# A change to a kernel

A Trainium2 kernel in raw Bass. Each change is traced through the code before it is run; then its result is given, and at the end why.

## The inputs

From the reference program:

~~~python
kernel_name = 'mk_seq_postln_d1_jaxref_r8_d150b4'
~~~

The reference program's inputs, by name, type and shape:

~~~text
L0_attn_x: float32 [16, 512, 128]
L0_attn_gamma: float32 [128]
L0_attn_w_q: float32 [128, 128]
L0_attn_w_kv: float32 [128, 256]
L0_attn_w_out: float32 [128, 128]
L0_ffn_w1_w: float32 [512, 128]
L0_ffn_w1_s: float32 [512]
L0_ffn_w2_w: float32 [512, 128]
L0_ffn_w2_s: float32 [512]
L0_ffn_h1_w: float32 [512, 512]
L0_ffn_h1_s: float32 [512]
L0_ffn_h2_w: float32 [512, 512]
L0_ffn_h2_s: float32 [512]
L0_ffn_w3_w: float32 [128, 512]
L0_ffn_w3_s: float32 [128]
~~~

## The kernel

This version passes the check below. Parts that the changes do not touch are left out, as marked.

~~~python
from contextlib import ExitStack
import concourse.bass as bass
from concourse import mybir
F32 = mybir.dt.float32
F32R = mybir.dt.float32r
ALU = mybir.AluOpType
ACT = mybir.ActivationFunctionType
AX = mybir.AxisListType
P = 128
H, DH = 8, 16
MAIN, PROD8, ONE, LIN = 128, 128, 136, 137
FEAT, DUP, HEAD = 153, 153, 160
SIG, DEN = 16, 17
VS = DH + 1
KV = P + H * VS
REST = FEAT - MAIN
LN_EPS, DEN_EPS, NORM_EPS = 1e-5, 1e-5, 1e-12
FRONT, MIDDLE, FFN, TAIL = range(4)
RING = (
    ("stateT", MIDDLE, 0), ("restT", MIDDLE, 1), ("xT", FRONT, 2), ("acc0", MIDDLE, 0), ("acc1", MIDDLE, 1),
    ("kv0", FRONT, 3), ("kv1", FRONT, 2), ("kv2", FRONT, 3), ("kv3", FRONT, 2), ("qT", FRONT, 0), ("out", MIDDLE, 1),
    ("sq0", FRONT, 2), ("sq1", FRONT, 1), ("rest0", FRONT, 3), ("sq2", FRONT, 0), ("sq3", FRONT, 2), ("sq4", FRONT, 1),
    ("rest1", FRONT, 3), ("sq5", FRONT, 0), ("sq6", FRONT, 2), ("state", FRONT, 1), ("sq7", FRONT, 3))
FPS = (
    ("a0", FFN, 0), ("b0", FFN, 1), ("a1", FFN, 2), ("b1", FFN, 3), ("a2", FFN, 0), ("b2", FFN, 1), ("a3", FFN, 2),
    ("b3", FFN, 3), ("yT", TAIL, 0), ("two0", FFN, 1), ("two1", FFN, 2), ("two2", FFN, 3), ("two3", FFN, 0),
    ("three0", FFN, 1), ("three1", FFN, 3), ("three2", FFN, 2), ("x1T", MIDDLE, 0), ("three3", FFN, 1), ("y", FFN, 3))
def is_positive(count):
    return not isinstance(count, int) or count > 0
def bank_of(table, what):
    return next(b for w, _, b in table if w == what)
def writes_before(table, batches, t, what, bank=None):
    if not isinstance(t, int):
        full = max(stage for _, stage, _ in table)
        per_step = sum(bank in (None, b) for _, _, b in table)
        return per_step * (t - full) + writes_before(table, batches, full, what, bank)
    at = [w for w, _, _ in table].index(what)
    return sum(bank in (None, b) and (step < t or n < at) and 0 <= step - stage < batches
               for step in range(t + 1) for n, (_, stage, b) in enumerate(table))
def build(nc, x, w_q, w_kv, w_out, w1t, w2t, h1t, h2t, w3t, scales, consts, sel_d, out):
    B, N, D = x.shape
    HID = w1t.shape[1]
    NT = N // P
    KT = HID // P
    assert D == P and H * DH == P and NT == 4 and KT == 4 and B % 2 == 0
    x_d = x.rearrange("b (p j) d -> b p j d", j=NT)
    out_d = out.rearrange("b (p j) d -> b p j d", j=NT)
    with ExitStack() as ctx:
        def sb(name, shape, dt=F32):
            return ctx.enter_context(nc.sbuf_tensor(name, shape, dt))
        def sem(name):
            return ctx.enter_context(nc.semaphore(name))
        ring = ctx.enter_context(nc.psum_tensor("ring", [P, 4, 512], F32))
        fps = ctx.enter_context(nc.psum_tensor("fps", [P, 4, 512], F32))
# ... lines 55 to 61 left out
        ident = const[:, 0:P]
# ... lines 63 to 65 left out
        sel_raw = sb("sel_raw", [P, 5 * P])
        sel = sb("sel", [P, 5 * P], F32R)
        neg_half = const_cols[:, 0:NT]
# ... lines 69 to 74 left out
        WN = oh2 + KT * HID
        LOADS = (2, 1, 1, 1)
        w_parts = ((0, o3), (o3, oh1), (oh1, oh2), (oh2, WN))
        half = KT * HID // 2
        CHECKS = ((0, o3, 0), (o3, oh1, 1), (oh1, oh1 + half, 2), (oh1 + half, oh2, 2), (oh2, oh2 + half, 3),
                  (oh2 + half, WN, 3))
        w_hi = sb("w_hi", [P, WN], F32R)
        w_raw = sb("w_raw", [P, WN])
        x_b = [sb(f"x_b{p}", [P, NT, D]) for p in range(2)]
        sq = sb("sq", [P, NT, D])
        ss = sb("ss", [P, NT])
        ssc = sb("ssc", [P, NT])
        rn = sb("rn", [P, NT])
        xn = sb("xn", [P, NT, D])
        xnT_hi = sb("xnT_hi", [P, N], F32R)
        xnT_lo = sb("xnT_lo", [P, N], F32R)
        v_one = sb("v_one", [P, NT, H, 2 * DH])
        phi_k = sb("phi_k", [P, NT, H, HEAD])
        k_half = sb("k_half", [P, 2, H])
        k_mid = sb("k_mid", [P, 2, H, DH])
        qT = [sb(f"qT{g}", [P, N], F32R) for g in range(2)]
        phiT = sb("phiT", [P, H, N])
        restq = [sb(f"restq{g}", [P, N]) for g in range(2)]
# ... lines 98 to 122 left out
        zrstd = sb("zrstd", [P, NT])
        table_use = sb("table_use", [P, 1])
        lo_sums = sb("lo_sums", [P, len(CHECKS)])
        lo_sum = sb("lo_sum", [1, 1])
        consts_loaded, scales_loaded, sel_loaded = sem("consts_loaded"), sem("scales_loaded"), sem("sel_loaded")
        sel_ready = sem("sel_ready")
        qkv_w_loaded, w_out_loaded = sem("qkv_w_loaded"), sem("w_out_loaded")
        ffn_w_loaded = [sem(f"ffn_w_loaded{n}") for n in range(4)]
        x_loaded = [sem(f"x_loaded{p}") for p in range(2)]
        stored = sem("stored")
        consts_set = sem("consts_set")
        qkv_w_ready = sem("qkv_w_ready")
        w_hi_ready = [sem(f"w_hi_ready{part}") for part in range(4)]
        lo_sums_ready, lo_sums_added, lo_sum_ready = (sem(n) for n in ("lo_sums_ready", "lo_sums_added", "lo_sum_ready"))
        sq_ready, ss_ready, ssc_ready, rn_ready, xn_ready = (
            sem(n) for n in ("sq_ready", "ss_ready", "ssc_ready", "rn_ready", "xn_ready"))
        x_hi_ready, q_hi_ready, q_lo_ready = sem("x_hi_ready"), sem("q_hi_ready"), sem("q_lo_ready")
        ring_full = sem("ring_full")
        ring_free = [sem(f"ring_free{b}") for b in range(4)]
# ... lines 142 to 155 left out
        block = ctx.enter_context(nc.Block())
        def peeled(step, t):
            step(t, t % 2, *(0 <= t - stage < B for stage in range(4)))
        def steps_from_2(eng, step):
            peeled(step, 2)
            with eng.Fori(0, B // 2 - 2) as r:
                for half in range(2):
                    step(2 * r + 3 + half, (1 + half) % 2, True, True, True, True)
            for t in range(B - 1, B + 3):
                peeled(step, t)
        def written(table, t, what):
            return writes_before(table, B, t, what) + 1
        def read(table, t, what):
            return writes_before(table, B, t, what, bank_of(table, what)) + 1
        def is_step(t, n):
            return isinstance(t, int) and t == n
        def round_weights(eng, ops, part):
            a, b = w_parts[part]
            eng.wait_ge(ffn_w_loaded[part], 16 * LOADS[part])
            for c in range(a, b, N):
                op = ops.tensor_copy(w_hi[:, c:c + N], w_raw[:, c:c + N])
            op.then_inc(w_hi_ready[part], 1)
        def products(eng, j):
            base = phi_k[:, j, :, LIN:LIN + DH]
            part, (hs, hn), (es, en) = base.ap[0], base.ap[1], base.ap[2]
            fixed = bass.AP(base.tensor, base.offset, [part, [hs, hn], [0, 7], [es, en]])
            moved = bass.AP(base.tensor, base.offset + es, [part, [hs, hn], [1, 7], [es, en]])
            out = phi_k[:, j, :, DH:MAIN].rearrange("p h (s e) -> p h s e", e=DH)
            return eng.tensor_tensor(out, fixed, moved, ALU.mult)
        @block.sync
        def _(sp):
            sp.dma_start(x_b[0][:, :, :], x_d[0]).then_inc(x_loaded[0], 16)
            sp.dma_start(w_qkv_raw[:, 0:2 * P], w_kv).then_inc(qkv_w_loaded, 16)
            sp.dma_start(w_qkv_raw[:, 2 * P:], w_q).then_inc(qkv_w_loaded, 16)
            def load_ffn_weights(part, *weights):
                for o, w in weights:
                    k, n = w.shape[0] // P, w.shape[1]
                    sp.dma_start(w_raw[:, o:o + k * n].rearrange("p (k n) -> p k n", k=k),
                                 w.rearrange("(k p) n -> p k n", p=P)).then_inc(ffn_w_loaded[part], 16)
            def step(t, par, front, middle, ffn, tail):
                if front and not is_step(t, B - 1):
                    if middle:
                        sp.wait_ge(ring_free[bank_of(RING, "out")], read(RING, t, "out"))
                    sp.dma_start(x_b[1 - par][:, :, :],
                                 x_d[bass.ds(t + 1, 1)].rearrange("b p j d -> (b p) j d")
                                 ).then_inc(x_loaded[1 - par], 16)
                if tail:
                    sp.wait_ge(out_ready, t - 2)
                    sp.dma_start(out_d[bass.ds(t - 3, 1)].rearrange("b p j d -> (b p) j d"), o_b[:, :, :])\
                        .then_inc(stored, 16)
            load_ffn_weights(0, (o1, w1t), (o2, w2t))
            load_ffn_weights(1, (o3, w3t))
            sp.dma_start(sel_raw[:, :], sel_d).then_inc(sel_loaded, 16)
            peeled(step, 0)
            load_ffn_weights(2, (oh1, h1t))
            load_ffn_weights(3, (oh2, h2t))
            sp.dma_start(w_o[:, :], w_out).then_inc(w_out_loaded, 16)
            peeled(step, 1)
            steps_from_2(sp, step)
            sp.wait_ge(stored, 16 * B)
        @block.tensor
        def _(pe):
            def bank_wait(table, free, t, what):
                before = read(table, t, what) - 1
                if is_positive(before):
                    pe.wait_ge(free[bank_of(table, what)], before)
            def transpose_x(t):
                pe.wait_ge(xn_ready, t + 1)
                bank_wait(RING, ring_free, t, "xT")
                for j in range(NT):
                    mm = nc.tensor.transpose(ring[:, bank_of(RING, "xT"), j * P:(j + 1) * P], xn[:, j, :], ident)
                mm.then_inc(ring_full, 1)
                if is_step(t, 0):
                    keep_busy(256)
                    keep_busy(256)
            def project_kv(t, j):
                if j == 0:
                    pe.wait_ge(ring_free[bank_of(RING, "xT")], read(RING, t, "xT"))
                    if is_step(t, 0):
                        pe.wait_ge(qkv_w_ready, 7)
                bank_wait(RING, ring_free, t, f"kv{j}")
                for n, (x_part, w_part) in enumerate(((xnT_hi, w_qkv_hi), (xnT_hi, w_qkv_lo), (xnT_lo, w_qkv_hi))):
                    mm = nc.tensor.matmul(ring[:, bank_of(RING, f"kv{j}"), 0:KV], x_part[:, j * P:(j + 1) * P],
                                          w_part[:, 0:KV], start=(n == 0), stop=(n == 2))
                mm.then_inc(ring_full, 1)
            def project_q(t):
                bank_wait(RING, ring_free, t, "qT")
                for n, (x_part, w_part) in enumerate(((xnT_hi, w_qkv_hi), (xnT_hi, w_qkv_lo), (xnT_lo, w_qkv_hi))):
                    mm = nc.tensor.matmul(ring[:, bank_of(RING, "qT"), :], w_part[:, KV:], x_part[:, :],
                                          start=(n == 0), stop=(n == 2))
                mm.then_inc(ring_full, 1)
            def wait_q_lo(t, g):
                if g == 0:
                    pe.wait_ge(q_lo_ready, t + 1)
                else:
                    pe.wait_ge(ring_free[bank_of(RING, "qT")], read(RING, t, "qT"))
            def sums_of_q(t, f):
                g, l = f // 4, f % 4
                if f == 0 and is_step(t, 0):
                    pe.wait_ge(sel_ready, 1)
                if l == 0:
                    wait_q_lo(t, g)
                bank_wait(RING, ring_free, t, f"sq{f}")
                nc.tensor.matmul(ring[:, bank_of(RING, f"sq{f}"), :], sel[:, l * P:(l + 1) * P], qT[g][:, :],
                                 start=True, stop=True).then_inc(ring_full, 1)
            def rest_of_q(t, g):
                wait_q_lo(t, g)
                bank_wait(RING, ring_free, t, f"rest{g}")
                nc.tensor.matmul(ring[:, bank_of(RING, f"rest{g}"), :], sel[:, 4 * P:5 * P], qT[g][:, :],
                                 start=True, stop=True).then_inc(ring_full, 1)
            def state(t):
                bank = bank_of(RING, "state")
                bank_wait(RING, ring_free, t, "state")
                for g in range(2):
                    for j in range(NT):
# ... lines 271 to 273 left out
                        for hh in range(4):
                            mm = nc.tensor.matmul(ring[32 * hh:32 * hh + 32, bank, g * FEAT:(g + 1) * FEAT],
                                                  v_one[:, j, 4 * g + hh, :], phi_k[:, j, 4 * g + hh, 0:FEAT],
                                                  start=(j == 0 and g == 0), stop=(j == NT - 1),
                                                  skip_group_check=True)
                mm.then_inc(ring_full, 1)
            def transpose_state(t):
                pe.wait_ge(ring_free[bank_of(RING, "state")], read(RING, t - 1, "state"))
                bank_wait(RING, ring_free, t, "stateT")
                for g in range(2):
                    mm = nc.tensor.transpose(ring[:, bank_of(RING, "stateT"), g * P:(g + 1) * P],
                                             st[:, g, 0:MAIN], ident)
                mm.then_inc(ring_full, 1)
            def transpose_rest(t):
                pe.wait_ge(st_rest_ready, t)
                bank_wait(RING, ring_free, t, "restT")
                nc.tensor.transpose(ring[:, bank_of(RING, "restT"), 0:P],
                                    st_rest[:, :, :, :].rearrange("p g j f -> p (g j f)"), ident).then_inc(ring_full, 1)
            def apply_main(t):
                pe.wait_ge(ring_free[bank_of(RING, "stateT")], read(RING, t, "stateT"))
                for g in range(2):
                    bank_wait(RING, ring_free, t, f"acc{g}")
                for g in range(2):
                    for hh in range(4):
                        f = 4 * (hh // 2) + 2 * g + hh % 2
                        if (g, hh) == (1, 3):
                            pe.wait_ge(ring_free[bank_of(RING, "restT")], read(RING, t, "restT"))
                        nc.tensor.matmul(ring[32 * hh:32 * hh + 32, bank_of(RING, f"acc{g}"), :],
                                         w_main[:, g * P + 32 * hh:g * P + 32 * hh + 32], phiT[:, f, :],
                                         start=True, stop=False)
            def apply_rest(t):
                for g in range(2):
                    rows = slice(64 * g, 64 * g + 64)
                    for q in range(2):
                        heads = slice(64 * q, 64 * q + 64)
                        mm = nc.tensor.matmul(ring[heads, bank_of(RING, f"acc{g}"), :], w_rest[rows, heads],
                                              restq[q][rows, :], start=False, stop=True)
                    mm.then_inc(ring_full, 1)
            def project_out(t):
                pe.wait_ge(att_ready, t)
                bank_wait(RING, ring_free, t, "out")
                for j in range(NT):
                    mm = nc.tensor.matmul(ring[:, bank_of(RING, "out"), j * P:(j + 1) * P],
                                          att[:, j * P:(j + 1) * P], w_o[:, :], start=True, stop=True)
                mm.then_inc(ring_full, 1)
            def transpose_x1(t, par):
                pe.wait_ge(x1_ready, t)
                bank_wait(FPS, f_free, t, "x1T")
                for j in range(NT):
                    mm = nc.tensor.transpose(fps[:, bank_of(FPS, "x1T"), j * P:(j + 1) * P], x1[par][:, j, :], ident)
                mm.then_inc(f_full, 1)
            def product(bank, o, hi, lo, start, stop, in_full, wait_lo=None):
                w = w_raw if in_full else w_hi
                if in_full:
                    hi, lo = hi.bitcast(F32), lo.bitcast(F32)
                nc.tensor.matmul(fps[:, bank, :], w[:, o:o + P], hi, start=start, stop=False)
                if wait_lo is not None:
                    pe.wait_ge(*wait_lo)
                return nc.tensor.matmul(fps[:, bank, :], w[:, o:o + P], lo, start=False, stop=stop)
            def layer1(t, m, in_full):
                for what, o in ((f"a{m}", o1), (f"b{m}", o2)):
                    bank_wait(FPS, f_free, t, what)
                    if what == "a0":
                        pe.wait_ge(f_free[bank_of(FPS, "x1T")], read(FPS, t - 1, "x1T"))
                    product(bank_of(FPS, what), o + m * P, x1T[0][:, :], x1T[1][:, :], True, True, in_full)\
                        .then_inc(f_full, 1)
            def hidden(t, what, o, wide, src, made_by, m, tiles, in_full):
                for k in tiles:
# ... lines 342 to 347 left out
                    elif m == 0:
                        pe.wait_ge(gelu_hi_ready, 2 * KT * (t - 2) + KT * ("two", "three").index(made_by) + k + 1)
                        wait_lo = f_free[bank_of(FPS, f"{made_by}{k}")], read(FPS, t, f"{made_by}{k}")
                    mm = product(bank_of(FPS, what), o + k * wide + m * P, hid[src][0][:, k, :],
                                 hid[src][1][:, k, :], k == 0, k == KT - 1, in_full, wait_lo)
                    if k == KT - 1:
                        mm.then_inc(f_full, 1)
            def layer2(t, m, tiles, in_full):
                hidden(t, f"two{m}", oh1, HID, 0, None, m, tiles, in_full)
            def layer3(t, m, tiles, in_full):
                hidden(t, f"three{m}", oh2, HID, 1, "two", m, tiles, in_full)
            def layer4(t, tiles, in_full):
                hidden(t, "y", o3, D, 0, "three", 0, tiles, in_full)
            def transpose_y(t):
                pe.wait_ge(f_free[bank_of(FPS, "y")], read(FPS, t - 1, "y"))
                bank_wait(FPS, f_free, t, "yT")
                for j in range(NT):
                    mm = nc.tensor.transpose(fps[:, bank_of(FPS, "yT"), j * P:(j + 1) * P], yT[:, j * P:(j + 1) * P],
                                             ident)
                mm.then_inc(f_full, 1)
            def steps_with(in_full):
                def step(t, par, front, middle, ffn, tail):
# ... lines 370 to 383 left out
                            sums_of_q(1, f)
                        rest_of_q(1, 1)
                        sums_of_q(1, 5)
                        sums_of_q(1, 6)
                        state(1)
                        sums_of_q(1, 7)
                    if middle:
                        transpose_state(t)
                        transpose_rest(t)
                    if front:
                        transpose_x(t)
                    if ffn:
                        layer1(t, 2, in_full)
                        layer1(t, 3, in_full)
                    if middle:
                        apply_main(t)
                        apply_rest(t)
                    if tail:
                        transpose_y(t)
# ... lines 403 to 405 left out
                    if ffn:
                        layer2(t, 0, (0, 1, 2), in_full)
                    if front:
                        project_kv(t, 2)
                        project_kv(t, 3)
                    if ffn:
                        layer2(t, 1, (0, 1, 2), in_full)
                        layer2(t, 0, (3,), in_full)
                        layer2(t, 1, (3,), in_full)
                    if front:
                        project_q(t)
                    if ffn:
                        layer2(t, 2, (0, 1, 2), in_full)
                    if middle:
                        project_out(t)
                    if ffn:
                        layer2(t, 2, (3,), in_full)
                        layer2(t, 3, (0, 1, 2, 3), in_full)
                    if front:
# ... lines 425 to 467 left out
            def keep_busy(columns):
                ones = v_one[:, :, :, :].rearrange("p j h e -> p (j h e)")
                nc.tensor.matmul(fps[:, 0, 0:columns], ones[:, 0:P], ones[:, 0:columns], start=True, stop=True)
# ... lines 471 to 474 left out
            def second_step():
                transpose_state(1)
                transpose_rest(1)
                transpose_x(1)
                apply_main(1)
                apply_rest(1)
                for j in range(NT):
                    project_kv(1, j)
                project_q(1)
                pe.wait_ge(w_out_loaded, 16)
                project_out(1)
                pe.wait_ge(lo_sums_ready, len(CHECKS))
                nc.tensor.matmul(fps[0:1, 3, 0:len(CHECKS)], half_c, lo_sums[:, :], start=True, stop=True)\
                    .then_inc(lo_sums_added, 1)
# ... lines 489 to 497 left out
        def _(act):
            def square(t, par):
                act.wait_ge(x_loaded[par], 8 * (t + 2 - par))
                if is_positive(t):
                    act.wait_ge(ss_ready, t)
                nc.scalar.activation(sq[:, :, :], x_b[par][:, :, :], ACT.Square).then_inc(sq_ready, 1)
            def ring_copy(t, what, out, in_, scale=1.0, last=True):
                act.wait_ge(ring_full, written(RING, t, what))
                op = nc.scalar.activation(out, in_, ACT.Copy, scale=scale)
                if last:
                    op.then_inc(ring_free[bank_of(RING, what)], 1)
            def x_hi(t):
                act.wait_ge(ring_full, written(RING, t, "xT"))
                nc.scalar.activation(xnT_hi[:, :], ring[:, bank_of(RING, "xT"), :], ACT.Copy).then_inc(x_hi_ready, 1)
            def copy_kv(t, j):
                bank = ring[:, bank_of(RING, f"kv{j}"), :]
                k = bank[:, 0:P].rearrange("p (h e) -> p h e", e=DH)
                v = bank[:, P:KV].rearrange("p (h e) -> p h e", e=VS)
                ring_copy(t, f"kv{j}", phi_k[:, j, :, LIN:LIN + DH], k, last=False)
                ring_copy(t, f"kv{j}", phi_k[:, j, :, DUP:HEAD], k[:, :, 0:HEAD - DUP], last=False)
                ring_copy(t, f"kv{j}", v_one[:, j, :, 0:VS], v)
            def copy_q(t):
                act.wait_ge(ring_full, written(RING, t, "qT"))
                bank = ring[:, bank_of(RING, "qT"), :]
                nc.scalar.activation(qT[0][0:64, :], bank[0:64, :], ACT.Copy).then_inc(q_hi_ready, 1)
                nc.scalar.activation(qT[1][64:P, :], bank[64:P, :], ACT.Copy).then_inc(q_hi_ready, 1)
            def square_sums(t, *tiles):
                for f in tiles:
                    act.wait_ge(ring_full, written(RING, t, f"sq{f}"))
                    bank = bank_of(RING, f"sq{f}")
                    nc.scalar.activation(phiT[:, f, :], ring[:, bank, :], ACT.Square).then_inc(ring_free[bank], 1)
            def square_rest(t, g):
                bank = bank_of(RING, f"rest{g}")
                act.wait_ge(ring_full, written(RING, t, f"rest{g}"))
                nc.scalar.activation(restq[g][:, :], ring[:, bank, :], ACT.Square, bias=shift_c)\
                    .then_inc(ring_free[bank], 1)
            def x1_hi(t):
                act.wait_ge(f_full, written(FPS, t, "x1T"))
                nc.scalar.activation(x1T[0][:, :], fps[:, bank_of(FPS, "x1T"), :], ACT.Copy).then_inc(x1hi_ready, 1)
            def weights_low_bits(n):
                a, b, part = CHECKS[n]
                act.wait_ge(ffn_w_loaded[part], 16 * LOADS[part])
                if n > 0:
                    act.wait_ge(lo_sums_ready, n)
                unused = hid[1][1][:, :, :].rearrange("p k n -> p (k n)")
                low = w_raw[:, a:b].bitcast(mybir.dt.uint16).rearrange("p (n two) -> p n two", two=2)[:, :, 0]
                nc.scalar.activation(unused[:, 0:b - a], low, ACT.Copy, accum_out=lo_sums[:, n:n + 1])\
                    .then_inc(lo_sums_ready, 1)
            def state_copy(t):
                ring_copy(t, "state", st[:, :, :].rearrange("p g f -> p (g f)"),
                          ring[:, bank_of(RING, "state"), 0:2 * FEAT])
            def load_table(function, source=half_c):
                nc.scalar.activation(table_use[:, :], source, function)
            def silu(t, m):
                act.wait_ge(f_full, written(FPS, t, f"a{m}"))
                if m >= 2:
                    act.wait_ge(f_free[bank_of(FPS, f"b{m - 2}")], read(FPS, t, f"b{m - 2}"))
                nc.scalar.activation(gate[:, m % 2, :], fps[:, bank_of(FPS, f"a{m}"), :], ACT.Silu,
                                     scale=s1_c[:, m:m + 1]).then_inc(f_free[bank_of(FPS, f"a{m}")], 1)
            def gate_hi(t, m):
                act.wait_ge(f_free[bank_of(FPS, f"b{m}")], read(FPS, t, f"b{m}"))
                nc.scalar.activation(hid[0][0][:, m, :], h32[:, m, :], ACT.Copy).then_inc(hi_ready, 1)
            def gelu(t, layer, m):
                what = f"{('two', 'three')[layer]}{m}"
                act.wait_ge(f_full, written(FPS, t, what))
                scale = (hs1_c, hs2_c)[layer][:, m:m + 1]
                bank = bank_of(FPS, what)
                nc.scalar.activation(hid[1 - layer][0][:, m, :], fps[:, bank, :], ACT.Gelu, scale=scale)\
                    .then_inc(gelu_hi_ready, 1)
                nc.scalar.activation(fps[:, bank, :], fps[:, bank, :], ACT.Gelu, scale=scale)\
                    .then_inc(gelu_ready, 1)
            def copy_y(t):
                act.wait_ge(f_full, written(FPS, t, "y"))
                nc.scalar.activation(yT[:, :], fps[:, bank_of(FPS, "y"), :], ACT.Copy, scale=s3_c)\
                    .then_inc(f_free[bank_of(FPS, "y")], 1)
            def step(t, par, front, middle, ffn, tail):
# ... lines 574 to 586 left out
                if ffn and not is_step(t, 2):
                    silu(t, 0)
                if middle:
                    square_sums(t - 1, 7)
                if ffn and not is_step(t, 2):
                    silu(t, 1)
                if middle:
                    ring_copy(t, "stateT", w_main[:, :], ring[:, bank_of(RING, "stateT"), 0:2 * P], half_c)
                    ring_copy(t, "restT", w_rest[:, :], ring[:, bank_of(RING, "restT"), 0:P])
                if front:
                    x_hi(t)
                if is_step(t, 0):
                    act.wait_ge(sel_loaded, 16)
                    nc.scalar.activation(sel[:, :], sel_raw[:, :], ACT.Copy).then_inc(sel_ready, 1)
                if is_step(t, 1):
                    weights_low_bits(3)
                    weights_low_bits(4)
                if ffn:
                    gate_hi(t, 0)
                    silu(t, 2)
                    gate_hi(t, 1)
                    silu(t, 3)
                    gate_hi(t, 2)
                    gate_hi(t, 3)
                if front:
                    copy_kv(t, 0)
                    copy_kv(t, 1)
                if ffn:
                    load_table(ACT.Gelu)
                if front:
                    copy_kv(t, 2)
                if is_step(t, 0):
                    copy_q(t)
                if front:
                    copy_kv(t, 3)
                if is_step(t, 1):
                    weights_low_bits(5)
                if ffn:
                    gelu(t, 0, 0)
                    gelu(t, 0, 1)
                if front and not is_step(t, 0):
                    copy_q(t)
                if ffn:
                    gelu(t, 0, 2)
                    gelu(t, 0, 3)
# ... lines 632 to 660 left out
                if front and not is_step(t, 0) and not is_step(t, 1):
                    square_sums(t, 6)
                if middle:
                    load_table(ACT.Silu)
            act.dma_start(col[:, :], scales).then_inc(scales_loaded, 16)
            act.dma_start(const[:, :], consts).then_inc(consts_loaded, 16)
            act.wait_ge(consts_set, 1)
            load_table(ACT.Square, v_one[:, 0, 0, 0:1])
            square(0, 0)
            weights_low_bits(0)
            act.wait_ge(consts_loaded, 16)
            peeled(step, 0)
            peeled(step, 1)
            act.wait_ge(scales_loaded, 16)
            steps_from_2(act, step)
        @block.vector
        def _(dve):
            def sum_squares(t):
                dve.wait_ge(sq_ready, t + 1)
                nc.vector.tensor_reduce(ss[:, :], sq[:, :, :], AX.X, ALU.add).then_inc(ss_ready, 1)
                dve.wait_ge(ss_ready, t + 1)
                if is_positive(t):
                    dve.wait_ge(rn_ready, t)
                nc.vector.tensor_scalar(ssc[:, :], ss[:, :], NORM_EPS ** 2, 1.0 / D, ALU.max, ALU.mult)\
                    .then_inc(ssc_ready, 1)
            def phi_k_main(t, j):
                dve.wait_ge(ring_free[bank_of(RING, f"kv{j}")], read(RING, t, f"kv{j}"))
                products(nc.vector, j).then_inc(phi_k_ready, 1)
            def x_lo(t):
                bank = bank_of(RING, "xT")
                dve.wait_ge(x_hi_ready, t + 1)
                nc.vector.tensor_tensor(xnT_lo[:, :], ring[:, bank, :], xnT_hi[:, :].bitcast(F32), ALU.subtract)\
                    .then_inc(ring_free[bank], 1)
            def q_lo(t):
                bank = bank_of(RING, "qT")
                dve.wait_ge(q_hi_ready, 2 * t + 1)
                nc.vector.tensor_tensor(qT[0][64:P, :], ring[0:64, bank, :], qT[0][0:64, :].bitcast(F32), ALU.subtract)\
                    .then_inc(q_lo_ready, 1)
                dve.wait_ge(q_hi_ready, 2 * t + 2)
                nc.vector.tensor_tensor(qT[1][0:64, :], ring[64:P, bank, :], qT[1][64:P, :].bitcast(F32),
                                        ALU.subtract).then_inc(ring_free[bank], 1)
            def normalise(t):
                for g in range(2):
                    bank = bank_of(RING, f"acc{g}")
                    dve.wait_ge(ring_full, written(RING, t, f"acc{g}"))
                    nc.vector.transpose(num_tok[:, g * N:(g + 1) * N], ring[:, bank, :]).then_inc(ring_free[bank], 1)
                num = num_tok.rearrange("p (g b e) -> p g b e", g=2, e=32)
                for g in range(2):
                    dve.wait_ge(ring_free[bank_of(RING, f"acc{g}")], read(RING, t, f"acc{g}"))
                nc.vector.tensor_scalar(den[:, :, :], num[:, :, :, DEN], DEN_EPS, None, ALU.max).then_inc(den_ready, 1)
                dve.wait_ge(den_ready, t)
                nc.vector.reciprocal(rden[:, :, :], den[:, :, :]).then_inc(rden_ready, 1)
# ... lines 713 to 718 left out
            def norm_scale(n, sm, mv2, rs, s_mv, s_rs, dst, ready):
                dve.wait_ge(s_mv, n + 1)
                dve.wait_ge(s_rs, n + 1)
                for j in range(NT):
                    op = nc.vector.tensor_scalar(dst[:, j, :], sm[:, j, :], mv2[:, j, 0:1], rs[:, j:j + 1],
                                                 ALU.subtract, ALU.mult)
                op.then_inc(ready, 1)
# ... lines 726 to 757 left out
            def x1_lo(t):
                bank = bank_of(FPS, "x1T")
                dve.wait_ge(x1hi_ready, t)
                nc.vector.tensor_tensor(x1T[1][:, :], fps[:, bank, :], x1T[0][:, :].bitcast(F32),
                                        ALU.subtract).then_inc(f_free[bank], 1)
            def gate_mult(t, m):
                a, b = f"a{m}", f"b{m}"
                dve.wait_ge(f_full, written(FPS, t, b))
                dve.wait_ge(f_free[bank_of(FPS, a)], read(FPS, t, a))
                nc.vector.scalar_tensor_tensor(out=h32[:, m, :], in0=fps[:, bank_of(FPS, b), :],
                                               scalar=s2_c[:, m:m + 1], in1=gate[:, m % 2, :], op0=ALU.mult,
                                               op1=ALU.mult).then_inc(f_free[bank_of(FPS, b)], 1)
            def gate_lo(t, m):
                dve.wait_ge(hi_ready, KT * (t - 2) + m + 1)
                nc.vector.tensor_tensor(hid[0][1][:, m, :], h32[:, m, :], hid[0][0][:, m, :].bitcast(F32),
                                        ALU.subtract).then_inc(split_ready, 1)
            def gelu_tile(t, layer, m):
                bank = bank_of(FPS, f"{('two', 'three')[layer]}{m}")
                hi, lo = hid[1 - layer][0][:, m, :], hid[1 - layer][1][:, m, :]
                dve.wait_ge(gelu_ready, 2 * KT * (t - 2) + KT * layer + m + 1)
                nc.vector.tensor_tensor(lo, fps[:, bank, :], hi.bitcast(F32), ALU.subtract)\
                    .then_inc(f_free[bank], 1)
# ... lines 780 to 833 left out
                    norm_scale(t - 3, z, zmv, zrstd, zmv_ready, zrstd_ready, o_b, out_ready)
            def square_sums(t, f):
                bank = bank_of(RING, f"sq{f}")
                dve.wait_ge(ring_full, written(RING, t, f"sq{f}"))
                nc.vector.tensor_copy(phiT[:, f, :], ring[:, bank, :]).then_inc(sum_copied, 1)
                dve.wait_ge(sum_copied, 1)
                nc.vector.tensor_tensor(phiT[:, f, :], phiT[:, f, :], ring[:, bank, :], ALU.mult)\
                    .then_inc(ring_free[bank], 1)
            def first_step():
                x_lo(0)
                phi_k_main(0, 0)
                phi_k_main(0, 1)
                q_lo(0)
                phi_k_main(0, 2)
                phi_k_main(0, 3)
                sum_squares(1)
                square_sums(0, 6)
            def second_step():
                round_weights(dve, nc.vector, 0)
                round_weights(dve, nc.vector, 1)
                round_weights(dve, nc.vector, 2)
                x_lo(1)
                round_weights(dve, nc.vector, 3)
                normalise(1)
                phi_k_main(1, 0)
                sum_x1(1, 0)
                dve.wait_ge(lo_sums_added, 1)
                nc.vector.tensor_reduce(lo_sum[:, :], fps[0:1, 3, 0:len(CHECKS)], AX.X, ALU.add)\
                    .then_inc(lo_sum_ready, 1)
                norm_scale(0, x1p, mv, rstd, mv_ready, rstd_ready, x1[0], x1_ready)
                q_lo(1)
                x1_lo(1)
                phi_k_main(1, 1)
                phi_k_main(1, 2)
                phi_k_main(1, 3)
                sum_squares(2)
# ... lines 870 to 872 left out
            w_v = w_qkv[:, P:KV].rearrange("p (h e) -> p h e", e=VS)
            nc.vector.tensor_scalar(w_qkv[:, 0:P], w_qkv_raw[:, 0:P], gam_c, None, ALU.mult).then_inc(qkv_w_ready, 1)
            nc.vector.tensor_scalar(w_v[:, :, 0:DH], w_qkv_raw[:, P:2 * P].rearrange("p (h e) -> p h e", e=DH), gam_c,
                                    None, ALU.mult).then_inc(qkv_w_ready, 1)
            nc.vector.tensor_scalar(w_qkv[:, KV:], w_qkv_raw[:, 2 * P:], gam_c, DH ** -0.5, ALU.mult, ALU.mult)\
                .then_inc(qkv_w_ready, 1)
            dve.wait_ge(qkv_w_ready, 3)
            nc.vector.tensor_reduce(w_sum[:, :], w_qkv[:, 0:P].rearrange("p (h e) -> p h e", e=DH), AX.X, ALU.add)\
                .then_inc(qkv_w_ready, 1)
            dve.wait_ge(qkv_w_ready, 4)
            nc.vector.tensor_scalar(w_v[:, :, SIG], w_sum[:, :], 0.5, None, ALU.mult).then_inc(qkv_w_ready, 1)
            dve.wait_ge(qkv_w_ready, 5)
            nc.vector.tensor_copy(w_qkv_hi[:, :], w_qkv[:, :]).then_inc(qkv_w_ready, 1)
            dve.wait_ge(qkv_w_ready, 6)
            nc.vector.tensor_tensor(w_qkv_lo[:, :], w_qkv[:, :], w_qkv_hi[:, :].bitcast(F32), ALU.subtract)\
                .then_inc(qkv_w_ready, 1)
            first_step()
            second_step()
            steps_from_2(dve, step)
        @block.gpsimd
        def _(pool):
            def normed_x(t, par):
                pool.wait_ge(ssc_ready, t + 1)
                nc.gpsimd.tensor_tensor(rn[:, :], ssc[:, :], neg_half, ALU.pow).then_inc(rn_ready, 1)
                pool.wait_ge(rn_ready, t + 1)
                if is_positive(t):
                    pool.wait_ge(ring_full, written(RING, t - 1, "xT"))
                nc.gpsimd.tensor_tensor(xn[:, :, :], x_b[par][:, :, :],
                                        rn[:, :].unsqueeze(2).to_broadcast([P, NT, D]), ALU.mult)\
                    .then_inc(xn_ready, 1)
            def k_small(t, pair):
                j0 = 2 * pair
                for j in (j0, j0 + 1):
                    pool.wait_ge(ring_free[bank_of(RING, f"kv{j}")], read(RING, t, f"kv{j}"))
                if is_positive(2 * t + pair):
                    pool.wait_ge(k_small_ready, 2 * t + pair)
                k = phi_k[:, j0:j0 + 2, :, LIN:LIN + DH]
                half_sum, ones = (v_one[:, j0:j0 + 2, :, n] for n in (SIG, DEN))
                nc.gpsimd.tensor_tensor(k_half[:, :, :], half_sum, neg_half[:, 0:2].unsqueeze(2).to_broadcast([P, 2, H]),
                                        ALU.subtract).then_inc(k_half_ready, 1)
                nc.gpsimd.tensor_tensor(phi_k[:, j0:j0 + 2, :, ONE], ones, half_sum, ALU.subtract)
                pool.wait_ge(k_half_ready, 2 * t + pair + 1)
                nc.gpsimd.tensor_tensor(k_mid[:, :, :, :], k, k_half[:, :, :].unsqueeze(3).to_broadcast([P, 2, H, DH]),
                                        ALU.subtract).then_inc(k_mid_ready, 1)
                nc.gpsimd.tensor_tensor(phi_k[:, j0:j0 + 2, :, PROD8:PROD8 + 8], k[:, :, :, 0:8], k[:, :, :, 8:16],
                                        ALU.mult)
                pool.wait_ge(k_mid_ready, 2 * t + pair + 1)
                nc.gpsimd.tensor_tensor(phi_k[:, j0:j0 + 2, :, 0:DH], k, k_mid[:, :, :, :], ALU.mult)\
                    .then_inc(k_small_ready, 1)
            def spread_rest(t):
                pool.wait_ge(ring_free[bank_of(RING, "state")], read(RING, t - 1, "state"))
                nc.gpsimd.tensor_tensor(st_rest[:, :, :, 0:REST],
                                        st[:, :, MAIN:FEAT].unsqueeze(2).to_broadcast([P, 2, 2, REST]),
                                        mask_rest.unsqueeze(1).to_broadcast([P, 2, 2, REST]), ALU.mult)\
                    .then_inc(st_rest_ready, 1)
            def inv_std(n, var_ready, var, rs, rs_ready):
                pool.wait_ge(var_ready, n + 1)
                nc.gpsimd.tensor_tensor(rs[:, :], var[:, :], neg_half[:, :], ALU.pow).then_inc(rs_ready, 1)
            def step(t, par, front, middle, ffn, tail):
                if middle:
                    spread_rest(t)
# ... lines 934 to 937 left out
                if front:
                    k_small(t, 1)
                if middle:
                    inv_std(t - 1, veps_ready, veps, rstd, rstd_ready)
                if front and not is_step(t, B - 1):
                    normed_x(t + 1, 1 - par)
            nc.gpsimd.memset(v_one[:, :, :, :], 1.0)
            nc.gpsimd.memset(st_rest[:, :, :, :], 0.0).then_inc(consts_set, 1)
            pool.wait_ge(consts_loaded, 16)
            normed_x(0, 0)
            peeled(step, 0)
            spread_rest(1)
            k_small(1, 0)
            inv_std(0, veps_ready, veps, rstd, rstd_ready)
            pool.wait_ge(x1_ready, 1)
            k_small(1, 1)
            normed_x(2, 0)
            steps_from_2(pool, step)
def kernel(**inputs):
    import numpy as _np
    import concourse.bacc as _bacc
    from concourse import mybir as _mybir
    from concourse.bass_utils import run_bass_kernel_spmd as _run
    a = {k: _np.ascontiguousarray(v) for k, v in inputs.items()}
    data = {
        "x": a["L0_attn_x"], "w_q": a["L0_attn_w_q"], "w_kv": a["L0_attn_w_kv"], "w_out": a["L0_attn_w_out"],
    }
    by_half = data["w_q"].reshape(128, 2, 2, 2, DH).transpose(0, 2, 1, 3, 4)
    data["w_q"] = _np.ascontiguousarray(by_half.reshape(128, 128))
    data["w_out"] = _np.ascontiguousarray(data["w_out"].reshape(2, 4, DH, 128).transpose(1, 0, 2, 3).reshape(128, 128))
    for name in ("w1", "w2", "h1", "h2", "w3"):
        data[name] = _np.ascontiguousarray(a[f"L0_ffn_{name}_w"].T)
    columns = [a["L0_attn_gamma"]] + [a[f"L0_ffn_{name}_s"] for name in ("w3", "w1", "w2", "h1", "h2")]
    data["scales"] = _np.concatenate([c.reshape(-1, 128).T for c in columns], axis=1)
    row, f = _np.arange(128)[:, None], _np.arange(128)[None, :]
    rest = _np.arange(REST)[None, :]
    scale = _np.where(rest == ONE - MAIN, 1.0, 0.5)
# ... lines 975 to 988 left out
    for name, arr in data.items():
        arrays[f"in_{name}"] = arr
        args.append(nc.dram_tensor(f"in_{name}", arr.shape, _mybir.dt.from_np(arr.dtype), kind="ExternalInput").ap())
    args.append(nc.dram_tensor("out_0", data["x"].shape, _mybir.dt.float32, kind="ExternalOutput").ap())
# ... lines 993 to 996 left out
~~~

## The check

Each version is built for the chip and then run in the instruction-level simulator with its race detector on. The run must end, and the outputs must be finite and agree with the reference within bounds. A version can fail by a data race, a semaphore race, a deadlock, NaN or inf, wrong values, a read of memory that it has not written, or a refusal by the build. The simulator fills memory that was never written with NaN and refuses most reads of bytes that still belong to an earlier tile.

## Change 1, to the kernel above

~~~diff
--- before.py
+++ after.py
@@ -25,6 +25,7 @@
     ("a0", FFN, 0), ("b0", FFN, 1), ("a1", FFN, 2), ("b1", FFN, 3), ("a2", FFN, 0), ("b2", FFN, 1), ("a3", FFN, 2),
     ("b3", FFN, 3), ("yT", TAIL, 0), ("two0", FFN, 1), ("two1", FFN, 2), ("two2", FFN, 3), ("two3", FFN, 0),
     ("three0", FFN, 1), ("three1", FFN, 3), ("three2", FFN, 2), ("x1T", MIDDLE, 0), ("three3", FFN, 1), ("y", FFN, 3))
+UNUSED = {("xT", 0)}
 def is_positive(count):
     return not isinstance(count, int) or count > 0
 def bank_of(table, what):
@@ -35,9 +36,9 @@
         per_step = sum(bank in (None, b) for _, _, b in table)
         return per_step * (t - full) + writes_before(table, batches, full, what, bank)
     at = [w for w, _, _ in table].index(what)
-    return sum(bank in (None, b) and (step < t or n < at) and 0 <= step - stage < batches
-               for step in range(t + 1) for n, (_, stage, b) in enumerate(table))
-def build(nc, x, w_q, w_kv, w_out, w1t, w2t, h1t, h2t, w3t, scales, consts, sel_d, out):
+    return sum(bank in (None, b) and (step < t or n < at) and 0 <= step - stage < batches and (w, step) not in UNUSED
+               for step in range(t + 1) for n, (w, stage, b) in enumerate(table))
+def build(nc, x, x0T, w_q, w_kv, w_out, w1t, w2t, h1t, h2t, w3t, scales, consts, sel_d, out):
     B, N, D = x.shape
     HID = w1t.shape[1]
     NT = N // P
@@ -85,6 +86,7 @@
         ss = sb("ss", [P, NT])
         ssc = sb("ssc", [P, NT])
         rn = sb("rn", [P, NT])
+        x0_raw = sb("x0_raw", [P, N])
         xn = sb("xn", [P, NT, D])
         xnT_hi = sb("xnT_hi", [P, N], F32R)
         xnT_lo = sb("xnT_lo", [P, N], F32R)
@@ -129,6 +131,7 @@
         qkv_w_loaded, w_out_loaded = sem("qkv_w_loaded"), sem("w_out_loaded")
         ffn_w_loaded = [sem(f"ffn_w_loaded{n}") for n in range(4)]
         x_loaded = [sem(f"x_loaded{p}") for p in range(2)]
+        x0T_loaded, x0_lo_ready = sem("x0T_loaded"), sem("x0_lo_ready")
         stored = sem("stored")
         consts_set = sem("consts_set")
         qkv_w_ready = sem("qkv_w_ready")
@@ -185,6 +188,7 @@
         @block.sync
         def _(sp):
             sp.dma_start(x_b[0][:, :, :], x_d[0]).then_inc(x_loaded[0], 16)
+            sp.dma_start(x0_raw[:, :], x0T).then_inc(x0T_loaded, 16)
             sp.dma_start(w_qkv_raw[:, 0:2 * P], w_kv).then_inc(qkv_w_loaded, 16)
             sp.dma_start(w_qkv_raw[:, 2 * P:], w_q).then_inc(qkv_w_loaded, 16)
             def load_ffn_weights(part, *weights):
@@ -225,18 +229,23 @@
                 for j in range(NT):
                     mm = nc.tensor.transpose(ring[:, bank_of(RING, "xT"), j * P:(j + 1) * P], xn[:, j, :], ident)
                 mm.then_inc(ring_full, 1)
+            def project_kv(t, j):
                 if is_step(t, 0):
-                    keep_busy(256)
-                    keep_busy(256)
-            def project_kv(t, j):
-                if j == 0:
+                    if j == 0:
+                        pe.wait_ge(x0_lo_ready, 1)
+                        pe.wait_ge(qkv_w_ready, 7)
+                elif j == 0:
                     pe.wait_ge(ring_free[bank_of(RING, "xT")], read(RING, t, "xT"))
-                    if is_step(t, 0):
-                        pe.wait_ge(qkv_w_ready, 7)
                 bank_wait(RING, ring_free, t, f"kv{j}")
+                width = KV + P if is_step(t, 0) else KV
                 for n, (x_part, w_part) in enumerate(((xnT_hi, w_qkv_hi), (xnT_hi, w_qkv_lo), (xnT_lo, w_qkv_hi))):
-                    mm = nc.tensor.matmul(ring[:, bank_of(RING, f"kv{j}"), 0:KV], x_part[:, j * P:(j + 1) * P],
-                                          w_part[:, 0:KV], start=(n == 0), stop=(n == 2))
+                    mm = nc.tensor.matmul(ring[:, bank_of(RING, f"kv{j}"), 0:width], x_part[:, j * P:(j + 1) * P],
+                                          w_part[:, 0:width], start=(n == 0), stop=(n == 2))
+                mm.then_inc(ring_full, 1)
+            def transpose_q0():
+                for j in range(NT):
+                    pe.wait_ge(ring_free[bank_of(RING, f"kv{j}")], read(RING, 0, f"kv{j}"))
+                    mm = nc.tensor.transpose(ring[:, bank_of(RING, "qT"), j * P:(j + 1) * P], xn[:, j, :], ident)
                 mm.then_inc(ring_full, 1)
             def project_q(t):
                 bank_wait(RING, ring_free, t, "qT")
@@ -390,7 +399,7 @@
                     if middle:
                         transpose_state(t)
                         transpose_rest(t)
-                    if front:
+                    if front and not is_step(t, 0):
                         transpose_x(t)
                     if ffn:
                         layer1(t, 2, in_full)
@@ -412,7 +421,9 @@
                         layer2(t, 1, (0, 1, 2), in_full)
                         layer2(t, 0, (3,), in_full)
                         layer2(t, 1, (3,), in_full)
-                    if front:
+                    if is_step(t, 0):
+                        transpose_q0()
+                    elif front:
                         project_q(t)
                     if ffn:
                         layer2(t, 2, (0, 1, 2), in_full)
@@ -513,9 +524,14 @@
                 bank = ring[:, bank_of(RING, f"kv{j}"), :]
                 k = bank[:, 0:P].rearrange("p (h e) -> p h e", e=DH)
                 v = bank[:, P:KV].rearrange("p (h e) -> p h e", e=VS)
-                ring_copy(t, f"kv{j}", phi_k[:, j, :, LIN:LIN + DH], k, last=False)
-                ring_copy(t, f"kv{j}", phi_k[:, j, :, DUP:HEAD], k[:, :, 0:HEAD - DUP], last=False)
-                ring_copy(t, f"kv{j}", v_one[:, j, :, 0:VS], v)
+                scale = rn[:, j:j + 1] if is_step(t, 0) else 1.0
+                if is_step(t, 0):
+                    act.wait_ge(rn_ready, 1)
+                ring_copy(t, f"kv{j}", phi_k[:, j, :, LIN:LIN + DH], k, scale, last=False)
+                ring_copy(t, f"kv{j}", phi_k[:, j, :, DUP:HEAD], k[:, :, 0:HEAD - DUP], scale, last=False)
+                if is_step(t, 0):
+                    ring_copy(t, f"kv{j}", xn[:, j, :], bank[:, KV:KV + P], scale, last=False)
+                ring_copy(t, f"kv{j}", v_one[:, j, :, 0:VS], v, scale)
             def copy_q(t):
                 act.wait_ge(ring_full, written(RING, t, "qT"))
                 bank = ring[:, bank_of(RING, "qT"), :]
@@ -593,11 +609,8 @@
                 if middle:
                     ring_copy(t, "stateT", w_main[:, :], ring[:, bank_of(RING, "stateT"), 0:2 * P], half_c)
                     ring_copy(t, "restT", w_rest[:, :], ring[:, bank_of(RING, "restT"), 0:P])
-                if front:
+                if front and not is_step(t, 0):
                     x_hi(t)
-                if is_step(t, 0):
-                    act.wait_ge(sel_loaded, 16)
-                    nc.scalar.activation(sel[:, :], sel_raw[:, :], ACT.Copy).then_inc(sel_ready, 1)
                 if is_step(t, 1):
                     weights_low_bits(3)
                     weights_low_bits(4)
@@ -615,10 +628,12 @@
                     load_table(ACT.Gelu)
                 if front:
                     copy_kv(t, 2)
-                if is_step(t, 0):
-                    copy_q(t)
                 if front:
                     copy_kv(t, 3)
+                if is_step(t, 0):
+                    act.wait_ge(sel_loaded, 16)
+                    nc.scalar.activation(sel[:, :], sel_raw[:, :], ACT.Copy).then_inc(sel_ready, 1)
+                    copy_q(t)
                 if is_step(t, 1):
                     weights_low_bits(5)
                 if ffn:
@@ -667,6 +682,8 @@
             act.wait_ge(consts_set, 1)
             load_table(ACT.Square, v_one[:, 0, 0, 0:1])
             square(0, 0)
+            act.wait_ge(x0T_loaded, 16)
+            nc.scalar.activation(xnT_hi[:, :], x0_raw[:, :], ACT.Copy).then_inc(x_hi_ready, 1)
             weights_low_bits(0)
             act.wait_ge(consts_loaded, 16)
             peeled(step, 0)
@@ -840,12 +857,11 @@
                 nc.vector.tensor_tensor(phiT[:, f, :], phiT[:, f, :], ring[:, bank, :], ALU.mult)\
                     .then_inc(ring_free[bank], 1)
             def first_step():
-                x_lo(0)
                 phi_k_main(0, 0)
                 phi_k_main(0, 1)
-                q_lo(0)
                 phi_k_main(0, 2)
                 phi_k_main(0, 3)
+                q_lo(0)
                 sum_squares(1)
                 square_sums(0, 6)
             def second_step():
@@ -891,12 +907,15 @@
             steps_from_2(dve, step)
         @block.gpsimd
         def _(pool):
+            def norm_of_x(t):
+                pool.wait_ge(ssc_ready, t + 1)
+                if is_step(t, 1):
+                    pool.wait_ge(ring_free[bank_of(RING, "kv3")], read(RING, 0, "kv3"))
+                nc.gpsimd.tensor_tensor(rn[:, :], ssc[:, :], neg_half, ALU.pow).then_inc(rn_ready, 1)
             def normed_x(t, par):
-                pool.wait_ge(ssc_ready, t + 1)
-                nc.gpsimd.tensor_tensor(rn[:, :], ssc[:, :], neg_half, ALU.pow).then_inc(rn_ready, 1)
+                norm_of_x(t)
                 pool.wait_ge(rn_ready, t + 1)
-                if is_positive(t):
-                    pool.wait_ge(ring_full, written(RING, t - 1, "xT"))
+                pool.wait_ge(ring_full, written(RING, t - 1, "qT" if is_step(t, 1) else "xT"))
                 nc.gpsimd.tensor_tensor(xn[:, :, :], x_b[par][:, :, :],
                                         rn[:, :].unsqueeze(2).to_broadcast([P, NT, D]), ALU.mult)\
                     .then_inc(xn_ready, 1)
@@ -944,7 +963,10 @@
             nc.gpsimd.memset(v_one[:, :, :, :], 1.0)
             nc.gpsimd.memset(st_rest[:, :, :, :], 0.0).then_inc(consts_set, 1)
             pool.wait_ge(consts_loaded, 16)
-            normed_x(0, 0)
+            pool.wait_ge(x_hi_ready, 1)
+            nc.gpsimd.tensor_tensor(xnT_lo[:, :], x0_raw[:, :], xnT_hi[:, :].bitcast(F32), ALU.subtract)\
+                .then_inc(x0_lo_ready, 1)
+            norm_of_x(0)
             peeled(step, 0)
             spread_rest(1)
             k_small(1, 0)
@@ -960,8 +982,9 @@
     from concourse.bass_utils import run_bass_kernel_spmd as _run
     a = {k: _np.ascontiguousarray(v) for k, v in inputs.items()}
     data = {
-        "x": a["L0_attn_x"], "w_q": a["L0_attn_w_q"], "w_kv": a["L0_attn_w_kv"], "w_out": a["L0_attn_w_out"],
+        "x": a["L0_attn_x"], "x0T": None, "w_q": a["L0_attn_w_q"], "w_kv": a["L0_attn_w_kv"], "w_out": a["L0_attn_w_out"],
     }
+    data["x0T"] = _np.ascontiguousarray(data["x"][0].reshape(128, 4, 128).transpose(2, 1, 0).reshape(128, 512))
     by_half = data["w_q"].reshape(128, 2, 2, 2, DH).transpose(0, 2, 1, 3, 4)
     data["w_q"] = _np.ascontiguousarray(by_half.reshape(128, 128))
     data["w_out"] = _np.ascontiguousarray(data["w_out"].reshape(2, 4, DH, 128).transpose(1, 0, 2, 3).reshape(128, 128))
~~~

### Trace

1. The diff, in order.
   - `UNUSED` and `writes_before`: drops ("xT", step 0) from the `ring_full` and `ring_free[2]` counts.
   - `build`: gains `x0T`, buffer `x0_raw` [128, 512] fp32, and semaphores `x0T_loaded` and `x0_lo_ready`.
   - Sync queue: one DMA into `x0_raw`.
   - PE: both `keep_busy(256)` calls go. `project_kv(0, j)` waits on `x0_lo_ready` and uses a wider product. `transpose_q0` is new. `transpose_x(0)` is skipped, and `transpose_q0` replaces `project_q(0)`.
   - ACT: `copy_kv` scales by `rn` at step 0 and writes `xn`. `x_hi(0)` is skipped and replaced by a rounding of `x0_raw` into `xnT_hi`. The `sel` copy and `copy_q(0)` move later.
   - DVE: `x_lo(0)` goes and `q_lo(0)` moves after the phi_k products.
   - Pool: `norm_of_x` is split out of `normed_x`. The prologue makes `xnT_lo` and calls `norm_of_x(0)` in place of `normed_x(0, 0)`.
   - Host: `data["x0T"]`.

2. Counts. At step 0 only FRONT entries run, now kv0, kv1, kv2, kv3, qT and so on. `written(RING, 0, "kv0")` = 1, and qT gives 5. PE increments `ring_full` once per kv tile and once in `transpose_q0`, which makes kv0 1 and qT 5. Bank 2 holds kv1 and kv3 with reads 1 and 2; bank 3 holds kv0 and kv2 with reads 1 and 2. For a register `t`, `full` is 1 for RING and the recursive call covers steps 0 and 1, so the exclusion is carried. FPS has no "xT". The tables agree.

3. Shapes. KV = 128 + 8·17 = 264, so the width is 392. That is 1568 bytes, inside a 2 KiB bank and below 512 columns. `w_qkv_hi` has 264 + 128 = 392 columns by its uses `0:KV` and `KV:`. The slice `bank[:, KV:KV + P]` is therefore q in token rows. `transpose_q0` turns it into [q column, j·128 + p], the layout of `project_q`.

4. Host order. `reshape(128, 4, 128).transpose(2, 1, 0)` gives d, j, p, so column j·128 + p is token p of tile j, as the transposes of `xn[:, j, :]` gave. `rn[:, j:j + 1]` scales the same tokens. Every projected column, SIG included, is linear in x, so scaling afterwards is equivalent. The placeholder None keeps the dictionary order x, x0T, w_q, which fits the signature of `build`; it is filled on the next line.

5. Who writes `x0_raw`, `xnT_hi` and `xnT_lo` before the PE reads them? ACT waits `x0T_loaded` at 16, writes `xnT_hi` and raises `x_hi_ready` to 1. Pool waits for that, writes `xnT_lo` and raises `x0_lo_ready`, on which PE waits for j = 0. Pool reads and writes SBUF only. The later `x_lo(1)` needs `x_hi_ready` 2, supplied by this increment and `x_hi(1)`. This chain closes.

6. Is `rn` overwritten while ACT still reads it? `norm_of_x(1)` waits `ring_free[2]` at 2, raised by the last copy of kv3. The Trainium skill (PSUM page) says the ScalarE queue is strict FIFO, and that last copy itself reads `rn`. `copy_kv` waits `rn_ready` 1 before its first read. Closed.

7. `xn` at step 0: ACT writes tile j before the final `v_one` copy, which releases the bank. `transpose_q0` waits for each of these reads. `normed_x(1)` then waits `ring_full` 5 before overwriting `xn`. `ident` is reached after ACT's own `consts_loaded` wait. The data order holds.

8. The removed call also carried an increment. `normed_x` ended in `.then_inc(xn_ready, 1)`, and the prologue used `normed_x(0, 0)` to bring `xn_ready` to 1. `norm_of_x(0)` increments only `rn_ready`. The new ACT write of `xn` passes `last=False`, so it increments nothing. Is the wait adjusted? `transpose_x` still begins with `pe.wait_ge(xn_ready, t + 1)`; its hunk starts below that line and leaves it alone.

9. Values by hand. Skipping `transpose_x(0)` avoids the wait for 1. In Pool's step 0, `normed_x(1, 1)` raises `xn_ready` from 0 to 1. In `second_step`, PE reaches `transpose_x(1)` and waits for 2. The next increment is in `normed_x(2, 0)`, which first executes `pool.wait_ge(ring_full, written(RING, 1, "xT"))`. That count is reached only when `transpose_x(1)` itself has run. Pool therefore waits for PE and PE for Pool.

10. Could another increment fill the gap? The passing version had wait t + 1 matched by exactly one increment per batch. A spare increment in the left-out lines would have let `transpose_x` run a batch early, so the scheme leaves no room for one. Pool would in fact stop even earlier: between the two calls it runs `k_small(1, 0)`, which waits for kv0 and kv1 of batch 1, and PE issues these after `transpose_x(1)`. `pool.wait_ge(x1_ready, 1)` stands before `normed_x(2, 0)` as well.

11. Remaining places. DVE reaches `q_lo(0)` after four phi_k products. ACT does `copy_kv(0, 3)`, `sel` and then `copy_q(0)`, needing only PE's `transpose_q0`, which needs only the kv copies. No cycle arises there. `sum_squares(1)` needs `rn_ready` 1, supplied. The left-out part of `steps_with` holds the rest of PE step 0 and does not bear on the `xn_ready` total. The Trainium skill does not say whether Pool may write an fp32r output; the opcode itself is one Pool already uses.

12. Weighing: step 0 appears consistent in value and order, and no earlier race was found. The missing `xn_ready` increment is independent of schedule: at step 1 PE needs 2, only 1 can be delivered, and the second depends on PE itself. The forecast is a deadlock at `transpose_x(1)`, with a small remaining chance of a build refusal over the Pool fp32r write.

Verdict before the run: it deadlocks (chance of passing: 3 in 100).

### Result

The version deadlocked.

~~~text
DeadlockException: Deadlock detected!
simulate(): machine quiescent with 13 timeline(s) still parked — deadlock:
  Core 0: PE waits for PL, PL waits for ACT, ACT waits for PE.
  The program has branches, so an instruction said to be still to come may never run.
  Core 0: PE is stuck at I-233 (EventSemaphore, just before kernel.py:230): xn_ready (Sem128) is 1 and must be >= 2. PL I-5433 (TensorTensor, kernel.py:919) would add 1, but comes 16 instructions after I-5408, where PL is stuck; 3 more instructions would add to it.
  Core 0: PL is stuck at I-5408 (EventSemaphore, just before kernel.py:930): ring_free3 (Sem136) is 5 and must be >= 6. ACT I-3717 (Activation, kernel.py:517) would add 1, but comes 7 instructions after 
~~~

## Why change 1 failed

Another version passed the same check. Against the failing version:

~~~diff
--- before.py
+++ after.py
@@ -224,7 +224,7 @@
                 if is_positive(before):
                     pe.wait_ge(free[bank_of(table, what)], before)
             def transpose_x(t):
-                pe.wait_ge(xn_ready, t + 1)
+                pe.wait_ge(xn_ready, t)
                 bank_wait(RING, ring_free, t, "xT")
                 for j in range(NT):
                     mm = nc.tensor.transpose(ring[:, bank_of(RING, "xT"), j * P:(j + 1) * P], xn[:, j, :], ident)
~~~

The change removed one increment of `xn_ready` and kept a wait that counts it. In the first kernel `normed_x(0, 0)` ended in `.then_inc(xn_ready, 1)`. The new prologue calls `norm_of_x(0)`, which raises only `rn_ready`, and ACT now writes batch 0's `xn` with `last=False`, so that write increments nothing.

Pool's `normed_x(1, 1)` takes `xn_ready` from 0 to 1. PE skips `transpose_x(0)`, then `transpose_x(1)` runs `pe.wait_ge(xn_ready, t + 1)` and needs 2: I-233 in the message. The 2 would come from I-5433, but Pool is stuck earlier, at I-5408. There `k_small(1, 0)` waits for kv0 of batch 1. Bank 3 gives five reads in step 0 (kv0, kv2, rest0, rest1, sq7), so the wait is for 6 and the count stays at 5. ACT would supply that read at I-3717 but waits for PE, likely in `x_hi(1)`; the message is cut off there.

The repair waits for `t`. From batch 1 on, `normed_x(t)` makes the t-th increment, so the wait again names its own batch's write. This cures the fault.

A chip would hang too: the code leaves the count unreachable, and the Trainium skill's page on hangs lists unsatisfiable semaphore waits as a cause. No chip run is shown. The deciding rule, one increment per counted batch, comes from the code.

The trace in hindsight. The forecast was right. Steps 8 and 9 decided it: the increment lost with `normed_x(0, 0)`, then 1 against 2. Step 10 placed Pool's stop at `k_small(1, 0)`, as the message does.

Step 9 is false where it says `normed_x(2, 0)` "first executes" the `ring_full` wait. It first calls `norm_of_x(2)`, which waits for `ssc_ready` 3 and then raises `rn_ready`; a wait on `rn_ready` 3 follows before the `ring_full` wait. The conclusion does not depend on this.

Step 12's doubt over the Pool write of `xnT_lo` in fp32r is settled for the build: the passing version keeps that line. Step 10's exclusion of a spare increment in left-out lines was inference; the message's value of 1 confirms it at this point.

To carry over. When a change drops the first call of a helper that ends in an increment and skips its matching wait, recount every later wait on that semaphore that is computed from the batch number.
